# A change to a kernel

A Trainium2 kernel in Tile. Each change is traced through the code before it is run; then its result is given, and at the end why.

## The inputs

The reference program's inputs, by name, type and shape:

~~~text
x: float32 [12500, 256]
src: int32 [200000]
dst: int32 [200000]
L0_gnn_W_pre: float32 [256, 256]
L0_gnn_b_pre: float32 [256]
L0_gnn_W1: float32 [256, 256]
L0_gnn_b1: float32 [256]
L0_gnn_W2: float32 [256, 256]
L0_gnn_b2: float32 [256]
L0_gnn_W_post: float32 [256, 256]
L0_gnn_b_post: float32 [256]
L1_gnn_weight: float32 [256, 256]
L1_gnn_attn_l: float32 [4, 64]
L1_gnn_attn_r: float32 [4, 64]
~~~

## The kernel

This version passes the check below. Parts that the changes do not touch are left out, as marked.

~~~python
from contextlib import ExitStack
import concourse.bass as bass
import concourse.tile as tile
from concourse import mybir
from concourse._compat import with_exitstack
from concourse.masks import make_identity
F32 = mybir.dt.float32
BF16 = mybir.dt.bfloat16
I32 = mybir.dt.int32
AF = mybir.ActivationFunctionType
ALU = mybir.AluOpType
AX = mybir.AxisListType
PSUM = bass.MemoryType.PSUM
DRAM = bass.MemoryType.DRAM
P = 128
# ... lines 16 to 18 left out
def general_path(
# ... lines 20 to 24 left out
    w_pre: bass.AP,
    b_pre: bass.AP,
    w1: bass.AP,
    b1: bass.AP,
# ... lines 29 to 36 left out
):
    nc = tc.nc
    N, D = x.shape
    (E,) = src.shape
    H, C = attn_l.shape
    KC = D // P
    WT = 2
    WN = WT * P
    NW = -(-N // WN)
    NT = NW * WT
    ET = -(-E // P)
    EG = -(-ET // P)
    U = -(-E // (NW * P)) + 2
    assert EG * P >= ET + U and N <= E and D == H * C
    DA = D + 2 * H
    const = ctx.enter_context(tc.tile_pool(name="const", bufs=1))
    work = ctx.enter_context(tc.tile_pool(name="work", bufs=2))
    psum = ctx.enter_context(tc.tile_pool(name="psum", bufs=2, space=PSUM))
    dram = ctx.enter_context(tc.tile_pool(name="dram", bufs=1, space=DRAM))
# ... lines 56 to 58 left out
    ident = const.tile([P, P], F32, name="ident")
    make_identity(nc, ident)
    iota_n = const.tile([P, WN], F32, name="iota_n")
    nc.gpsimd.iota(iota_n, pattern=[[1, WN]], base=0, channel_multiplier=0,
# ... lines 63 to 69 left out
    dinv = const.tile([P, NT], F32, name="dinv")
# ... lines 71 to 80 left out
    with tc.tile_pool(name="prep", bufs=1) as prep:
# ... lines 82 to 98 left out
        wp = load_w(w_pre, "wp")
        bp = const.tile([P, KC], F32, name="bp")
        nc.scalar.dma_start(bp, b_pre.rearrange("(k p) -> p k", p=P))
        wa = load_w(w1, "wa")
# ... lines 103 to 105 left out
        nc.scalar.activation(src_f, src_r, AF.Copy)
        for g0 in range(0, EG, 4):
            g1 = min(g0 + 4, EG)
            for f, t in ((dst_f, dst_t), (src_f, src_t)):
                pt = psum.tile([P, 4, P], F32, name="pt")
                for g in range(g0, g1):
                    nc.tensor.transpose(pt[:, g - g0, :], f[:, g, :], ident)
                nc.vector.tensor_copy(t[:, g0 * P:g1 * P],
                                      pt[:, :g1 - g0, :].rearrange("p a b -> p (a b)"))
        nc.vector.tensor_copy(dst_i, dst_t[:, :NT])
        nc.vector.tensor_scalar(al_i, src_t[:, :NT], float(DA // H), float(D // H),
                                op0=ALU.mult, op1=ALU.add)
# ... lines 118 to 120 left out
        nc.vector.scalar_tensor_tensor(real, dst_f, float(NOWHERE), dst_f,
                                       op0=ALU.is_lt, op1=ALU.mult)
# ... lines 123 to 125 left out
        nc.gpsimd.iota(lo, pattern=[[0, EG], [WN, NW]], base=0, channel_multiplier=0,
                       allow_small_or_imprecise_dtypes=True)
        number = prep.tile([P, EG, NW], F32, name="number")
        nc.gpsimd.iota(number, pattern=[[P, EG], [0, NW]], base=0, channel_multiplier=1,
                       allow_small_or_imprecise_dtypes=True)
        may = prep.tile([P, EG, NW], F32, name="may")
        nc.vector.tensor_tensor(may, t_max[:, :, None].to_broadcast([P, EG, NW]), lo, ALU.is_ge)
        nc.vector.tensor_scalar(lo, lo, float(WN - 1), None, op0=ALU.add)
        below = prep.tile([P, EG, NW], F32, name="below")
        nc.vector.tensor_tensor(below, t_min[:, :, None].to_broadcast([P, EG, NW]), lo, ALU.is_le)
        nc.vector.tensor_mul(may, may, below)
        ends = prep.tile([P, EG, NW], F32, name="ends")
        nc.vector.scalar_tensor_tensor(ends, number, 1.0, may, op0=ALU.add, op1=ALU.mult)
        nc.vector.scalar_tensor_tensor(number, number, -float(NOWHERE), may,
                                       op0=ALU.add, op1=ALU.mult)
        both = prep.tile([P, 2, NW], F32, name="both")
        nc.vector.tensor_reduce(both[:, 0, :], number.rearrange("p g w -> p w g"), AX.X, ALU.min)
        nc.vector.tensor_reduce(both[:, 1, :], ends.rearrange("p g w -> p w g"), AX.X, ALU.max)
        col = prep.tile([NW, 2], F32, name="col")
        for i, op in ((0, ALU.min), (1, ALU.max)):
            pb = psum.tile([NW, P], F32, name="pt")
            nc.tensor.transpose(pb, both[:, i, :], ident)
# ... lines 148 to 150 left out
        for i in range(2):
            pc = psum.tile([1, NW], F32, name="pm")
            nc.tensor.transpose(pc, col[:, i:i + 1], ident[:NW, :NW])
            nc.vector.tensor_copy(bounds[:, i, :], pc)
    with tc.tile_pool(name="deg", bufs=1) as deg:
# ... lines 156 to 169 left out
        for t0 in range(0, ET, B):
# ... lines 171 to 173 left out
            for v, hot, m in ((place, hot_p, P), (tile_of, hot_t, NT)):
                nc.vector.tensor_tensor(hot[:, :n, :],
                                        v[:, t0:t0 + n, None].to_broadcast([P, n, m]),
                                        iota_b[:, None, :m].to_broadcast([P, n, m]), ALU.is_equal)
# ... lines 178 to 182 left out
        nc.vector.reciprocal(dinv, root)
    def load_x(w, name):
        t = work.tile([P, WT, D], F32, name=name, bufs=3)
        n0, n1 = w * WN, min((w + 1) * WN, N)
        k, r = divmod(n1 - n0, P)
        if k < WT:
            nc.vector.memset(t[:, k:, :], 0.0)
        if k:
            nc.sync.dma_start(t[:, :k, :],
                              x[n0:n0 + k * P, :].rearrange("(c p) d -> p c d", p=P))
        if r:
            nc.sync.dma_start(t[:r, k, :], x[n0 + k * P:n1, :])
        return t
    def normed(v):
        stats = work.tile([P, WT, 6], F32, name="stats")
        mv = work.tile([P, WT, 2], F32, name="mv")
        for c in range(WT):
            nc.vector.bn_stats(stats[:, c, :], v[:, c, :])
            nc.vector.bn_aggr(mv[:, c, :], stats[:, c, :])
        dev = work.tile([P, WT], F32, name="dev")
        nc.scalar.activation(dev, mv[:, :, 1], AF.Sqrt, bias=eps)
        nc.vector.reciprocal(dev, dev)
        h = work.tile([P, WT, D], F32, name="h")
        for c in range(WT):
            nc.vector.tensor_scalar(h[:, c, :], v[:, c, :], mv[:, c, 0:1], dev[:, c:c + 1],
                                    op0=ALU.subtract, op1=ALU.mult)
        return h
    def relu_turned(h):
        pt = psum.tile([P, KC, WT, P], F32, name="pt")
        for k in range(KC):
            for c in range(WT):
                nc.tensor.transpose(pt[:, k, c, :], h[:, c, k * P:(k + 1) * P], ident)
# ... lines 215 to 221 left out
    def to_table(ht, w_sb, w, table):
        for c in range(WT):
# ... lines 224 to 226 left out
            nc.vector.tensor_scalar(rows[:, t, :], po, dinv[:, t:t + 1], None, op0=ALU.mult)
        nc.gpsimd.dma_start(table[w * WN:(w + 1) * WN, :].rearrange("(c p) d -> p c d", p=P),
                            rows[:, w * WT:(w + 1) * WT, :])
    def add_edges(table):
        with tc.tile_pool(name="edges", bufs=2) as ep:
# ... lines 232 to 238 left out
                    to = ep.tile([P, U], F32, name="to")
# ... lines 240 to 258 left out
    def received(w, bias):
        h = work.tile([P, WT, D], F32, name="h")
        for c in range(WT):
            t = w * WT + c
            nc.vector.scalar_tensor_tensor(h[:, c, :], rows[:, t, :], dinv[:, t:t + 1], bias,
                                           op0=ALU.mult, op1=ALU.add)
        return h
    for w in range(NW):
        ht = relu_turned(normed(load_x(w, "xt")))
        pm = psum.tile([P, KC, WN], F32, name="pm")
        for m in range(KC):
            for k in range(KC):
                nc.tensor.matmul(pm[:, m, :], wp[:, k, m * P:(m + 1) * P], ht[:, k, :],
                                 start=(k == 0), stop=(k == KC - 1))
        h1 = work.tile([P, KC, WN], F32, name="h1")
        for m in range(KC):
            nc.scalar.activation(h1[:, m, :], pm[:, m, :], AF.Identity, bias=bp[:, m:m + 1])
        to_table(h1, wa, w, table1)
    wb = load_w(w2, "wb")
    b1r = load_row(b1, "b1r")
# ... lines 279 to 293 left out
    for w in range(NW):
        xb = load_x(w, "xt")
# ... lines 296 to 304 left out
        for c in range(WT):
            pm = psum.tile([P, DA], F32, name="pm")
            times(ht, wg, c, pm)
            nc.scalar.activation(got[:, c, :], pm, AF.Copy)
        nc.sync.dma_start(table3[w * WN:(w + 1) * WN, :].rearrange("(c p) d -> p c d", p=P), got)
    G = 7
    left = table3[:].rearrange("n (a h) -> (n a) h", h=H)
    with tc.tile_pool(name="att", bufs=2) as ap:
        for t0 in range(0, NT, G):
# ... lines 314 to 325 left out
            nc.vector.scalar_tensor_tensor(s[:, :g, :], s[:, :g, :], SLOPE, s[:, :g, :],
                                           op0=ALU.mult, op1=ALU.max)
            m = ap.tile([P, G], F32, name="m")
            nc.vector.tensor_reduce(m[:, :g], s[:, :g, :], AX.X, ALU.max)
            nc.vector.tensor_sub(s[:, :g, :], s[:, :g, :],
                                 m[:, :g, None].to_broadcast([P, g, H]))
# ... lines 332 to 334 left out
            nc.vector.tensor_mul(s[:, :g, :], s[:, :g, :],
                                 m[:, :g, None].to_broadcast([P, g, H]))
            res = ap.tile([P, G, D], F32, name="res", bufs=3)
            for j in range(g):
                part = ap.tile([P, H, C], F32, name="part")
                nc.vector.tensor_mul(part, xa[:, j, :D].rearrange("p (h c) -> p h c", h=H),
                                     s[:, j, :, None].to_broadcast([P, H, C]))
                mix = ap.tile([P, C], F32, name="mix")
                nc.vector.tensor_reduce(mix, part.rearrange("p h c -> p c h"), AX.X, ALU.add)
                nc.vector.tensor_add(res[:, j, :].rearrange("p (h c) -> p h c", h=H),
                                     rows[:, t0 + j, :].rearrange("p (h c) -> p h c", h=H),
                                     mix[:, None, :].to_broadcast([P, H, C]))
# ... lines 347 to 353 left out
def fast_path(
# ... lines 355 to 360 left out
    w_pre: bass.AP,
    b_pre: bass.AP,
    w1: bass.AP,
    b1: bass.AP,
# ... lines 365 to 372 left out
):
    nc = tc.nc
    N, D = x.shape
    (E,) = src.shape
    H, C = attn_l.shape
    KC = D // P
    J = 14
    CE = J * P
    NCH = -(-E // CE)
    NT = -(-N // P)
    assert D == H * C
# ... lines 384 to 389 left out
    D1 = D + 4
    DA = D + 2 * H
    DR = D + H
    G = 7
    NG = NT // G
    assert NG * G == NT
    nj = [min(J, -(-(E - c * CE) // P)) for c in range(NCH)]
    complete = [min(max((M * c - LAG) // P, 0), NT) for c in range(NCH)] + [NT]
    assert NCH <= P and complete[NCH - 1] >= NT - 2
    const = ctx.enter_context(tc.tile_pool(name="fconst", bufs=1))
    dram = ctx.enter_context(tc.tile_pool(name="fdram", bufs=1, space=DRAM))
    table1 = dram.tile([NT * P, D1], F32, name="ftable1")
# ... lines 402 to 405 left out
    assert AC * J == NT and AC * CE <= E and XW < NT
# ... lines 407 to 410 left out
    roots = dram.tile([NT, P], F32, name="roots")
    ident = const.tile([P, P], F32, name="fident")
    make_identity(nc, ident)
    iota_w = const.tile([P, P], F32, name="iota_w")
    nc.gpsimd.iota(iota_w, pattern=[[1, P]], base=0, channel_multiplier=0,
# ... lines 416 to 423 left out
    dinv = const.tile([P, NT], F32, name="fdinv")
    dinv2 = const.tile([P, NT], F32, name="fdinv2")
    root_t = const.tile([NT, P], F32, name="root_t")
# ... lines 427 to 435 left out
    nc.gpsimd.iota(lane, pattern=[[0, 1]], base=0, channel_multiplier=1,
                   allow_small_or_imprecise_dtypes=True)
    wf = const.tile([P, KC, D], F32, name="wf")
    bb = const.tile([2, D], F32, name="bb")
    RAW = 4
    KR = RAW * J
    assert KR <= P and KR * P <= E
    lohi = dram.tile([2, KR, P], BF16, name="lohi")
    ring = ctx.enter_context(ExitStack())
    gp = ring.enter_context(tc.tile_pool(name="fgots", bufs=1))
    d_src = gp.tile([P, KR], F32, name="d_src")
    raw_mv = gp.tile([P, KR, 2], F32, name="raw_mv")
    raw_sc = gp.tile([P, KR], F32, name="raw_sc")
# ... lines 449 to 452 left out
    def new_got():
        return gp.tile([P, J, D1], F32, name="fgot", bufs=RAW + 1)
    raw = [new_got() for c in range(RAW)]
    def raw_stats(c):
# ... lines 457 to 460 left out
        k = slice(c * J, (c + 1) * J)
        nc.scalar.activation(raw_sc[:, k], raw_mv[:, k, 1], AF.Sqrt, bias=eps)
    def raw_ends(c, both):
        lo, hi = both[:, :CE], both[:NT, CE:2 * CE]
        for v, n, i in ((lo, P, 0), (hi, NT, 1)):
            nc.sync.dma_start(v, lohi[i, c * J:(c + 1) * J, :].rearrange(
# ... lines 467 to 470 left out
    def raw_sources(c, ends, m, new_psum):
        lo, hi = ends
        for j0 in range(0, J, 4):
            j1 = min(j0 + 4, J)
            e = slice(j0 * P, j1 * P)
# ... lines 476 to 478 left out
            nc.vector.scalar_tensor_tensor(m[:NT, e], hi[:, e], lane[:NT], pt,
                                           op0=ALU.is_equal, op1=ALU.mult)
# ... lines 481 to 485 left out
    def raw_scaled(c):
        k = slice(c * J, (c + 1) * J)
        nc.vector.reciprocal(raw_sc[:, k], raw_sc[:, k])
        nc.vector.tensor_mul(raw_sc[:, k], raw_sc[:, k], d_src[:, k])
        nc.vector.scalar_tensor_tensor(raw_mv[:, k, 0], raw_mv[:, k, 0], -1.0, raw_sc[:, k],
                                       op0=ALU.mult, op1=ALU.mult)
        nc.vector.tensor_copy(raw[c][:, :, D], d_src[:, k])
        for j in range(J):
            v = raw[c][:, j, :D]
            i = c * J + j
            nc.scalar.activation(v, v, AF.Relu, bias=raw_mv[:, i, 0:1], scale=raw_sc[:, i:i + 1])
    with tc.tile_pool(name="fprep", bufs=1) as prep:
        LB = 16
        R = 2 * LB
        NL = 2 * LAG + P
        L = 7
        c_of = [0, 28, 56, 84, 105, NCH]
        NPT = len(c_of) - 1
        CP = [c_of[k + 1] - c_of[k] for k in range(NPT)]
        Q = [n // L for n in CP]
        I = J * max(Q)
        BLOCK = 4 * max(CP)
        JB = [min(BLOCK // n, J) for n in CP]
        NA = NT * P // LB
        AW = [(n * M + NL) // LB + 2 for n in CP]
        AW = [n + n % 2 for n in AW]
        assert all(n % L == 0 for n in CP) and M % LB == 0 and max(AW) <= 256
        a_of = [max(M * c - LAG, 0) // LB for c in c_of[:-1]]
        w_of = [0] + [((M * c - LAG) // P) // G * G for c in c_of[1:-1]] + [NT]
        last = E - (NCH - 1) * CE
        edges = ExitStack()
        rows_p = edges.enter_context(tc.tile_pool(name="frows", bufs=1))
        def load_edges(e, pad, name):
            t = rows_p.tile([NCH, CE], I32, name=name)
            if last < CE:
                nc.vector.memset(t[:, last:], pad)
            some = (NCH - 1) // 16 * 16
            for c0, c1 in ((0, some), (some, NCH - 1)):
                nc.sync.dma_start(t[c0:c1, :],
                                  e[c0 * CE:c1 * CE].rearrange("(c e) -> c e", e=CE))
            nc.sync.dma_start(t[NCH - 1:NCH, :last], e[None, (NCH - 1) * CE:])
            return t
        early_t = rows_p.tile([KR, 5 * P], F32, name="early")
# ... lines 529 to 548 stand in the diff
            for k in range(fetched, min(fetched + n, KR)):
                c, j = divmod(k, J)
                nc.gpsimd.indirect_dma_start(
# ... lines 552 to 564 stand in the diff
            g = len(xs)
            n0, n1 = g * G * P, min((g + 1) * G * P, N)
# ... lines 567 to 573 stand in the diff
            nc.sync.dma_start(xt[:, :k, :D],
                              x[n0:n0 + k * P, :].rearrange("(c p) d -> p c d", p=P))
            if r:
                nc.sync.dma_start(xt[:r, k, :D], x[n0 + k * P:n1, :])
            xs.append(xt)
        for g in range(XB):
            load_x()
            if g == 1:
                src_r = load_edges(src, 0, "fsrc_r")
        def new_hot_n():
            return prep.tile([I, L * max(AW)], BF16, name="hot_n", bufs=2)
        zeros = new_hot_n()[:1, :512]
        nc.gpsimd.memset(zeros, 0.0)
        slide = prep.tile([P, 2 * I - 1], BF16, name="slide")
        nc.gpsimd.memset(slide, 0.0)
        nc.gpsimd.memset(slide[:, I - 1:I], 1.0)
        iota_r = prep.tile([P, R, BLOCK], BF16, name="iota_r")
        nc.gpsimd.iota(iota_r, pattern=[[1, R], [0, BLOCK]], base=0, channel_multiplier=0,
                       allow_small_or_imprecise_dtypes=True)
        perm = prep.tile([NCH, NPT, max(Q), L], F32, name="perm")
        nc.gpsimd.memset(perm, 0.0)
        for k in range(NPT):
            p = perm[:, k, :Q[k], :]
            nc.gpsimd.affine_select(out=p, in_=p, compare_op=ALU.not_equal, fill=1.0,
                                    base=-c_of[k], pattern=[[-L, Q[k]], [-1, L]],
                                    channel_multiplier=1)
        mean = prep.tile([NCH, 1], F32, name="fmean")
        nc.gpsimd.iota(mean, pattern=[[0, 1]], base=-LAG, channel_multiplier=M,
                       allow_small_or_imprecise_dtypes=True)
        nc.gpsimd.tensor_scalar(mean, mean, 0.0, None, op0=ALU.max)
        mean_i = prep.tile([NCH, 1], I32, name="mean_i")
# ... lines 605 to 617 stand in the diff
        low = prep.tile([NCH, J], F32, name="low")
        nc.vector.tensor_copy(low, low_i)
        near = rows_p.tile([NCH, CE], F32, name="near_f")
        nc.vector.tensor_tensor(near.rearrange("c (j e) -> c j e", e=P),
                                dst_r.rearrange("c (j e) -> c j e", e=P),
                                low[:, :, None].to_broadcast([NCH, J, P]), ALU.subtract)
        by_kq = prep.tile([NCH, NPT, max(Q)], F32, name="by_kq")
        nc.vector.tensor_reduce(by_kq, perm, AX.X, ALU.add)
        by_kl = prep.tile([NCH, NPT, L], F32, name="by_kl")
        nc.vector.tensor_reduce(by_kl, perm.rearrange("c k q l -> c k l q"), AX.X, ALU.add)
        low_q = [prep.tile([NCH, J, q], F32, name=f"low_q{k}") for k, q in enumerate(Q)]
        for k, q in enumerate(Q):
            nc.gpsimd.tensor_mul(low_q[k], low[:, :, None].to_broadcast([NCH, J, q]),
                                 by_kq[:, k, None, :q].to_broadcast([NCH, J, q]))
        iota_a = prep.tile([I, L, max(AW)], BF16, name="iota_a")
        nc.gpsimd.iota(iota_a, pattern=[[0, L], [1, max(AW)]], base=0, channel_multiplier=0,
                       allow_small_or_imprecise_dtypes=True)
        base = prep.tile([NCH, 1], F32, name="base")
        nc.vector.tensor_copy(base, dst_r[:, 0:1])
        nc.vector.tensor_scalar(mean_i, mean_i, ~(P - 1), None, op0=ALU.bitwise_and)
        fetch(2)
# ... lines 639 to 641 left out
        mv = prep.tile([P, NT, 2], F32, name="fmv")
        sc = prep.tile([P, NT], F32, name="fsc")
        nb = prep.tile([P, NT], F32, name="fnb")
        def offsets():
            off = prep.tile([NCH, 1], F32, name="off")
            nc.gpsimd.tensor_copy(off, mean_i)
            nc.gpsimd.tensor_scalar(off, off, float(P * NT), None, op0=ALU.min)
            nc.gpsimd.tensor_sub(off, base, off)
            ok = prep.tile([NCH, 2], F32, name="ok")
            nc.gpsimd.tensor_sub(keeps[:, 1:2], mean, base)
            nc.gpsimd.tensor_scalar(keeps[:, 0:1], keeps[:, 1:2], 0.0, None, op0=ALU.is_le)
            nc.gpsimd.tensor_scalar(keeps[:, 1:2], keeps[:, 1:2], float(NL), float(P), op0=ALU.add,
                                    op1=ALU.min)
            nc.gpsimd.tensor_scalar(ok[:, 0:1], off, 0.0, None, op0=ALU.is_ge)
            nc.gpsimd.tensor_scalar(ok[:, 1:2], off, float(OFF), None, op0=ALU.is_le)
            for i in range(2):
                nc.gpsimd.tensor_mul(keeps[:, 0:1], keeps[:, 0:1], ok[:, i:i + 1])
            nc.gpsimd.tensor_scalar(off, off, 0.0, float(OFF), op0=ALU.max, op1=ALU.min)
            return off
        with tc.tile_pool(name="wpsum", bufs=2, space=PSUM) as psum:
            wpt = prep.tile([P, KC, D], F32, name="wpt")
            for k in range(KC):
                pt = psum.tile([P, D], F32, name="fw")
                for i in range(KC):
                    nc.tensor.transpose(pt[:, i * P:(i + 1) * P], wp[:, i, k * P:(k + 1) * P],
                                        ident)
                nc.scalar.activation(wpt[:, k, :], pt, AF.Copy)
            for i in range(KC):
                pw = psum.tile([P, D], F32, name="fw")
                for k in range(KC):
                    nc.tensor.matmul(pw, wpt[:, k, i * P:(i + 1) * P], wa[:, k, :],
                                     start=(k == 0), stop=(k == KC - 1))
                nc.scalar.activation(wf[:, i, :], pw, AF.Copy)
            pw = psum.tile([P, D], F32, name="fw")
            for k in range(KC):
                nc.tensor.matmul(pw[:1, :], bp[:, k:k + 1], wa[:, k, :], start=(k == 0),
                                 stop=(k == KC - 1))
            nc.scalar.activation(bb[:1, :], pw[:1, :], AF.Copy)
        with tc.tile_pool(name="fpsum", bufs=2, space=PSUM) as psum, \
                tc.tile_pool(name="cpsum", bufs=1, space=PSUM) as cpsum:
            AB = -(-NA // 512)
            count = [cpsum.tile([R, 512], F32, name=f"count{i}") for i in range(AB)]
            for i in range(AB):
                nc.tensor.matmul(count[i], zeros[:, :R], zeros, start=True, stop=False,
                                 skip_group_check=True)
            def turned(rows, t, copy):
                for j0 in range(0, J, 4):
                    n = min(4, J - j0)
                    pt = psum.tile([P, 4, NCH], F32, name="ft")
                    for j in range(j0, j0 + n):
                        nc.tensor.transpose(pt[:, j - j0, :], rows[:, j * P:(j + 1) * P],
                                            ident[:NCH, :NCH])
                    copy(t[:, j0:j0 + n, :], pt[:, :n, :])
            def by_act(o, i):
                nc.scalar.activation(o, i, AF.Copy)
# ... lines 697 to 699 left out
            for k, q in enumerate(Q):
                nc.tensor.matmul(pa[:J * q, k, :], low_q[k].rearrange("c j q -> c (j q)"),
                                 by_kl[:, k, :], start=True, stop=True)
                nc.scalar.activation(a_bf[:J * q, k, :], pa[:J * q, k, :], AF.Copy,
                                     scale=1.0 / LB, bias=-float(a_of[k]))
            def turn_to():
                to_f = dst_r.bitcast(F32)
                nc.vector.tensor_scalar(to_f, dst_r, base, None, op0=ALU.subtract)
                turned(to_f, to_t.rearrange("p c j -> p j c"), by_act)
            def turn_src():
                src_f = src_r.bitcast(F32)
                nc.scalar.activation(src_f, src_r, AF.Copy)
                turned(src_f, src_t.rearrange("p c j -> p j c"), by_act)
            flipped = set()
            def flip(g):
                if g not in flipped:
                    flipped.add(g)
                    nc.vector.reciprocal(sc[:, g * G:(g + 1) * G], sc[:, g * G:(g + 1) * G])
            def stats(g):
                w0 = g * G
                st = prep.tile([P, G, 6], F32, name="fstats", bufs=2)
                for i in range(G):
                    nc.vector.bn_stats(st[:, i, :], xs[g][:, i, :D])
                if g:
                    flip(g - 1)
                for i in range(G):
                    nc.vector.bn_aggr(mv[:, w0 + i, :], st[:, i, :])
                nc.scalar.activation(sc[:, w0:w0 + G], mv[:, w0:w0 + G, 1], AF.Sqrt, bias=eps)
            parts = {}
            def count_block(k, j0):
                m = min(JB[k], J - j0)
                n, q_n, rows = CP[k], Q[k], J * Q[k]
                hot = prep.tile([P, R * BLOCK], BF16, name="hot_r", bufs=2)
                hot = hot[:, :R * m * n].rearrange("p (r j c) -> p r j c", j=m, c=n)
                near = near_t[:, None, j0:j0 + m, c_of[k]:c_of[k + 1]]
                nc.vector.tensor_tensor(
                    hot, near.to_broadcast([P, R, m, n]),
                    iota_r[:, :, :m * n].rearrange("p r (j c) -> p r j c", c=n), ALU.is_equal)
                if j0 == 0:
                    parts[k] = cpsum.tile([I, R, L], F32, name="tiles", bufs=2)[:rows]
                for j in range(m):
                    for q in range(q_n):
                        i = (j0 + j) * q_n + q
                        nc.tensor.matmul(parts[k], slide[:, I - 1 - i:I - 1 - i + rows],
                                         hot[:, :, j, q * L:(q + 1) * L], start=(i == 0),
                                         stop=(i == rows - 1))
            def place(k):
                rows, aw = J * Q[k], AW[k]
                tiles = prep.tile([I, R, L], BF16, name="tiles_b", bufs=2)[:rows]
                nc.scalar.activation(tiles, parts[k], AF.Copy)
                hot = new_hot_n()
                hot = hot[:rows, :L * aw].rearrange("i (l a) -> i l a", a=aw)
                nc.vector.tensor_tensor(hot, a_bf[:rows, k, :, None].to_broadcast([rows, L, aw]),
                                        iota_a[:rows, :, :aw], ALU.is_equal)
                a0, a1 = a_of[k], min(a_of[k] + aw, NA)
                for i in range(a0 // 512, -(-a1 // 512)):
                    b0, b1 = max(a0, i * 512), min(a1, (i + 1) * 512)
                    for l in range(L):
                        nc.tensor.matmul(count[i][:, b0 - i * 512:b1 - i * 512], tiles[:, :, l],
                                         hot[:, l, b0 - a0:b1 - a0], start=False, stop=False,
# ... lines 760 to 769 stand in the diff
                        i, o = divmod(a, 512)
                        m = min(end - a, 512 - o)
                        by_act(cs[r0:r0 + R, a - a0:a - a0 + m], count[i][:, o:o + m])
                        a += m
                parts[k] = psum.tile([P, NT], F32, name="fdegs", bufs=1)
                cq = cs.rearrange("r (w q) -> r q w", q=BQ)
                for q in range(BQ):
                    nc.tensor.matmul(parts[k][:, :nw], sel[:, q, :], cq[:, q, :],
                                     start=(q == 0), stop=(q == BQ - 1))
            def norms(k):
                w0, w1 = w_of[k], w_of[k + 1]
                nc.scalar.activation(deg[:, w0:w1], parts[k][:, :w1 - w0], AF.Copy, bias=1.0)
# ... lines 782 to 803 stand in the diff
                    if both and i % 2:
                        nc.vector.tensor_scalar(h, h, sc[:, w:w + 1], nb[:, w:w + 1],
                                                op0=ALU.mult, op1=ALU.add)
                        nc.vector.tensor_scalar(h, h, 0.0, None, op0=ALU.max)
                    else:
                        nc.scalar.activation(h, h, AF.Relu, bias=nb[:, w:w + 1],
                                             scale=sc[:, w:w + 1])
                nc.sync.dma_start(
                    table1[g * G * P:(g + 1) * G * P, :].rearrange("(c p) d -> p c d", p=P), t)
            blocks = [(k, j0) for k in range(NPT) for j0 in range(0, J, JB[k])]
            stats(0)
            n_stats, due, late = 1, [], None
            def one_more():
                nonlocal n_stats
                if n_stats < len(xs):
                    stats(n_stats)
# ... lines 820 to 833 stand in the diff
                    due.append((s + 2, k - 1 if k and j0 == 0 else k))
# ... lines 835 to 841 stand in the diff
                    turn_src()
                    edges.close()
# ... lines 844 to 852 stand in the diff
            while n_stats < NG or due:
# ... lines 854 to 863 stand in the diff
            nc.vector.tensor_copy(parts_d[:, 1, :], rest)
            nc.vector.tensor_sub(rest, rest, parts_d[:, 1, :])
            nc.vector.tensor_copy(parts_d[:, 2, :], rest)
            raw_hots(lohi_0)
            raw_sources(0, lohi_0, iota_r.rearrange("p r b -> p (r b)").bitcast(F32),
                        lambda: psum.tile([P, 4 * P], F32, name="ft"))
            raw_scaled(0)
            nc.vector.reciprocal(dinv2, deg)
        edges.close()
        wpsum = ctx.enter_context(ExitStack())
        psum = wpsum.enter_context(tc.tile_pool(name="kpsum", bufs=1, space=PSUM))
        pk = psum.tile([1, 2, P], F32, name="ft")
        nc.tensor.transpose(pk[:, 0, :NCH], off, ident[:NCH, :NCH])
        nc.vector.tensor_copy(offs, pk[:, 0, :NCH])
        some = prep.tile([P, 1], F32, name="degs")
        nc.vector.tensor_reduce(some, deg, AX.X, ALU.add)
        nc.tensor.transpose(pk[:, 1, :], some, ident)
        nc.vector.tensor_reduce(counted, pk[:, 1, :], AX.X, ALU.add)
        nc.vector.tensor_scalar(counted, counted, float(E + NT * P), None, op0=ALU.is_equal)
        wide = prep.tile([NCH, P], F32, name="wide")
        nc.vector.tensor_copy(wide, base.to_broadcast([NCH, P]))
        pb = psum.tile([P, NCH], F32, name="fb")
        nc.tensor.matmul(pb, wide, ident[:NCH, :NCH], start=True, stop=True)
        nc.vector.tensor_copy(base_b, pb)
        nc.vector.tensor_scalar(row_i, base_b[:, :AC], lane, float(XW * P - 1), op0=ALU.add,
                                op1=ALU.min)
# ... lines 890 to 896 stand in the diff
    b2c = const.tile([P, KC], F32, name="fb2c")
    bob = const.tile([P, D], F32, name="fbob")
    wg = const.tile([P, KC, DA], F32, name="fwg")
    def check_chunks(work, psum):
        last = E - (NCH - 1) * CE
        far = work.tile([P, 2, NCH], F32, name="far2", bufs=1)
        nc.vector.tensor_reduce(far[:, 0, :], to_t, AX.X, ALU.min)
        c, (n, r) = NCH - 1, divmod(last, P)
        nc.vector.tensor_reduce(far[:, 1, :c], to_t[:, :c, :], AX.X, ALU.max)
        nc.vector.tensor_reduce(far[:, 1, c:], to_t[:, c, None, :n], AX.X, ALU.max)
        if r:
            nc.vector.tensor_tensor(far[:r, 1, c:], far[:r, 1, c:], to_t[:r, c, n:n + 1], ALU.max)
        pt = psum.tile([P, KC + 2, P], F32, name="fpt", bufs=1)
        for i in range(2):
            nc.tensor.transpose(pt[:NCH, i, :], far[:, i, :], ident)
        ends = work.tile([NCH, 2], F32, name="far_ends", bufs=1)
        nc.vector.tensor_reduce(ends[:, 0:1], pt[:NCH, 0, :], AX.X, ALU.min)
        nc.vector.tensor_reduce(ends[:, 1:2], pt[:NCH, 1, :], AX.X, ALU.max)
        nc.vector.tensor_scalar(ends[:, 0:1], ends[:, 0:1], 0.0, None, op0=ALU.is_ge)
        nc.vector.tensor_tensor(ends[:, 1:2], ends[:, 1:2], keeps[:, 1:2], ALU.is_lt)
        nc.vector.tensor_mul(ends[:, 0:1], ends[:, 0:1], ends[:, 1:2])
        nc.vector.tensor_mul(ends[:, 0:1], ends[:, 0:1], keeps[:, 0:1])
        nc.tensor.transpose(pt[:1, 2, :NCH], ends[:, 0:1], ident[:NCH, :NCH])
        kept = work.tile([1, 1], F32, name="n_kept", bufs=1)
        nc.vector.tensor_reduce(kept, pt[:1, 2, :NCH], AX.X, ALU.add)
        nc.vector.tensor_add(kept, kept, counted)
        nc.vector.tensor_scalar(bad_row, kept, -1.0, float(NCH + 1), op0=ALU.mult, op1=ALU.add)
    def first_chunk():
        n0 = (NT - TW) * P
        for i in range(TW):
            nc.vector.tensor_scalar(from_0[:, i, :], src_t[:, 0, :], float(n0 + i * P), None,
                                    op0=ALU.subtract)
        nc.vector.tensor_scalar(src_0, src_t[:, 0, :], n0 - 1, None, op0=ALU.min)
        nc.vector.tensor_scalar(to_0, from_0[:, 0, :], 0.0, float(NOWHERE), op0=ALU.is_ge,
# ... lines 931 to 936 stand in the diff
        nc.scalar.dma_start(bob, b_post.partition_broadcast(P))
        for i, a in enumerate((attn_r, attn_l)):
            ar = work.tile([P, D], F32, name="far", bufs=1)
            nc.scalar.dma_start(ar, a.rearrange("h c -> (h c)").partition_broadcast(P))
            for k in range(KC):
                prod = work.tile([P, H, C], F32, name="fprod", bufs=1)
                nc.vector.tensor_mul(prod.rearrange("p h c -> p (h c)"), wg[:, k, :D], ar)
                nc.vector.tensor_reduce(wg[:, k, D + i * H:D + (i + 1) * H], prod, AX.X,
                                        ALU.add)
    def convolve(ep, table, stride, width, ahead, with_sum, psum, prepare, finish, lacking=False,
                 raw=()):
        state = {"w": 0, "n": 0}
        due, taken = [], {}
        new_rows = [max(min(P, NT * P - P * w - BW), 0) for w in range(NT)]
        def at(t, step, fills=None, then=None):
            d = {"t": t, "n": state["n"], "step": step, "fills": fills, "then": then}
            state["n"] += 1
            due.append(d)
            return d
# ... lines 956 to 971 left out
            sbuf = work.tile([1, LW_BUF], F32, name="sbuf", bufs=2) if with_sum else None
# ... lines 973 to 979 left out
        def turn_sums(rows, i, v):
            for k in range(KC):
                nc.tensor.transpose(v["pt"][:, i * KC + k, :], rows[:, k * P:(k + 1) * P], ident)
            if with_sum:
                nc.tensor.transpose(v["ps"][:, i, :], rows[:, D:D + 1], ident)
        def new_turned(v):
            v["pt"] = psum.tile([P, 2 * KC, P], F32, name="fturn", bufs=1)
            if with_sum:
                v["ps"] = psum.tile([1, 2, P], F32, name="fsum", bufs=1)
        state["buf"], state["at"] = new_buf(), 0
        for n0 in range(0, BW, P):
# ... lines 991 to 994 left out
            if with_sum:
                nc.vector.tensor_copy(state["buf"][1][:, n0:n0 + n], v["ps"][:, 0, :n])
# ... lines 997 to 1007 left out
        def one_hots(h, to):
            n = to.shape[1]
            nc.vector.tensor_tensor(h, iota_p[:, None, :].to_broadcast([P, n, P]),
                                    to[:, :, None].to_broadcast([P, n, P]), ALU.is_equal)
# ... lines 1012 to 1020 left out
        def late_sums():
# ... lines 1022 to 1024 left out
            assert stride == TW * P
# ... lines 1026 to 1033 left out
            nc.scalar.activation(many, px, AF.Copy)
            return many, [load_rows((NT - TW + i) * P, P) for i in range(TW)]
        def close(c, acc, t):
            sb = work.tile([P, width], F32, name="fsums", bufs=3)
            nc.scalar.activation(sb, acc, AF.Copy)
# ... lines 1039 to 1045 left out
            def add(now):
                buf, sbuf = state["buf"]
                off = nc.values_load(offs[0:1, c:c + 1], engines=(mybir.EngineType.DVE,),
# ... lines 1049 to 1051 left out
                b = buf[:, :, at0:at0 + BW][:, :, bass.ds(off, P)]
                nc.vector.tensor_add(b, b, v["pt"][:, :KC, :])
                if with_sum:
                    b = sbuf[:, at0:at0 + BW][:, bass.ds(off, P)]
                    nc.vector.tensor_add(b, b, v["ps"][:, 0, :])
                shift(now)
            def shift(now):
# ... lines 1059 to 1065 left out
                if w + 1 < NT:
                    nxt, nxs, a = buf, sbuf, a + P
                    if a + BW > LW_BUF:
# ... lines 1069 to 1071 left out
                        else:
                            nc.scalar.activation(nxt[:, :, :BW - P], buf[:, :, a0:], AF.Copy)
                        if with_sum:
                            nc.scalar.activation(nxs[:, :BW - P], sbuf[:, a0:], AF.Copy)
                    new = slice(a + BW - P, a + BW)
# ... lines 1077 to 1080 left out
                    if with_sum:
                        if rows is None:
                            nc.vector.memset(nxs[:, new], 0.0)
                        else:
                            nc.vector.tensor_copy(nxs[:, new], v["ps"][:, 1, :])
# ... lines 1086 to 1114 left out
        assert KC == TW
# ... lines 1116 to 1146 left out
    def in_psum(psum, w, name, shape, other, other_shape, bufs=1):
        if w + 1 < NT:
            return psum.tile(shape, F32, name=name, bufs=1)
        return psum.tile(other_shape, F32, name=other, bufs=bufs)
    def fills(w, name):
        return name if w + 1 < NT else name + "_last"
    def prepare1(work, w):
        fs = work.tile([2, P], F32, name="fins", bufs=4)
        nc.sync.dma_start(fs[1:2, :], root_t[w:w + 1, :])
        return fs
    def finish1(work, psum, w, buf, sbuf, fs):
        nc.vector.tensor_copy(fs[:1, :], sbuf[:, :P])
        v = {}
        def d():
# ... lines 1161 to 1163 left out
            nc.tensor.matmul(po, fs, bb, start=False, stop=True)
        def e():
            o = work.tile([P, D], F32, name="fo", bufs=3)
            nc.scalar.activation(o, v["po"], AF.Relu, scale=dinv2[:, w:w + 1])
# ... lines 1168 to 1173 left out
    with tc.tile_pool(name="psum1", bufs=1, space=PSUM) as psum, \
            tc.tile_pool(name="edges1", bufs=1) as ep, \
            tc.tile_pool(name="fwork1", bufs=2) as work:
        convolve(ep, table1, D1, D + 1, 4, True, psum, lambda w: prepare1(work, w),
                 lambda w, b, s, pre, _: finish1(work, psum, w, b, s, pre), raw=raw)
    ring.close()
    ap = ctx.enter_context(tc.tile_pool(name="fatt", bufs=2))
# ... lines 1181 to 1183 left out
    assert J % G == 0 and FROM > XW + 2 and FROM + J < NT - LW
# ... lines 1185 to 1187 left out
    def prepare2(work, w):
        n = min(P, N - w * P)
        rb = work.tile([P, P], F32, name="rb", bufs=3)
        nc.sync.dma_start(rb, roots[w:w + 1, :].rearrange("a p -> (a p)").partition_broadcast(P))
# ... lines 1192 to 1196 left out
    def finish2(work, psum, w, buf, pre, bias):
# ... lines 1198 to 1205 left out
        def e():
            y = work.tile([P, KC, P], F32, name="fy", bufs=1)
            for m in range(KC):
                nc.vector.scalar_tensor_tensor(y[:, m, :], v["root"], b2c[:, m:m + 1],
                                               v["pz"][:, m, :], op0=ALU.mult, op1=ALU.add)
# ... lines 1211 to 1218 left out
        def g():
            x2 = v["x2"] = work.tile([P, D], F32, name="fx2", bufs=3)
            nc.vector.scalar_tensor_tensor(x2, v["po"], dinv[:, w:w + 1], v["x"],
                                           op0=ALU.mult, op1=ALU.add)
# ... lines 1223 to 1225 left out
            mv = v["mv"] = work.tile([P, 2], F32, name="mv2")
            nc.vector.bn_aggr(mv, st)
            v["sc"] = work.tile([P, 1], F32, name="sc2")
            nc.scalar.activation(v["sc"], mv[:, 1:2], AF.Sqrt, bias=eps)
        def h():
            nc.vector.reciprocal(v["sc"], v["sc"])
            v["nb"] = work.tile([P, 1], F32, name="nb2")
            nc.vector.scalar_tensor_tensor(v["nb"], v["mv"][:, 0:1], -1.0, v["sc"],
                                           op0=ALU.mult, op1=ALU.mult)
            v["h"] = work.tile([P, D], F32, name="h2")
            nc.scalar.activation(v["h"], v["x2"], AF.Relu, bias=v["nb"], scale=v["sc"])
        def i():
            pt = v["pt2"] = in_psum(psum, w, "fpt", [P, KC, P], "fturn", [P, 2 * KC, P])
            for k in range(KC):
                nc.tensor.transpose(pt[:, k, :], v["h"][:, k * P:(k + 1) * P], ident)
        def k():
            v["ht"] = work.tile([P, KC, P], F32, name="ht2")
            nc.scalar.activation(v["ht"], v["pt2"][:, :KC, :], AF.Copy)
# ... lines 1244 to 1250 left out
        def r():
# ... lines 1252 to 1255 left out
            nc.scalar.activation(xa[:, d0:], v["px"], AF.Copy)
# ... lines 1257 to 1265 left out
        if 0 <= t < J:
# ... lines 1267 to 1272 left out
            def copied():
                nc.scalar.activation(early[t // G][:, t % G, :], v["ends"], AF.Copy)
# ... lines 1275 to 1289 left out
    with tc.tile_pool(name="psum2", bufs=1, space=PSUM) as psum, \
            tc.tile_pool(name="fwork2", bufs=2) as work, \
            tc.tile_pool(name="edges2", bufs=1) as ep:
# ... lines 1293 to 1306 left out
    with tc.tile_pool(name="fmixes", bufs=2) as mp, \
            tc.tile_pool(name="apsum", bufs=1, space=PSUM) as psum:
# ... lines 1309 to 1316 left out
        assert G == 7 and J % G == 0
        def keep(g):
# ... lines 1319 to 1331 left out
        def ends_of(g):
# ... lines 1333 to 1339 left out
            for i in range(n):
# ... lines 1341 to 1346 left out
                nc.scalar.activation(xa[:, i, :], px, AF.Copy)
        def mix(g):
            (t0, n), xa, xr = groups[g], ends.pop(g)[:, :groups[g][1], :], kept.pop(g)
# ... lines 1350 to 1360 left out
            nc.vector.scalar_tensor_tensor(s, s, SLOPE, s, op0=ALU.mult, op1=ALU.max)
            m = mp.tile([P, G], F32, name="fm")[:, :n]
            nc.vector.tensor_reduce(m, s, AX.X, ALU.max)
            nc.vector.tensor_sub(s, s, m[:, :, None].to_broadcast([P, n, H]))
# ... lines 1365 to 1368 left out
            nc.vector.tensor_mul(share, s, m[:, :, None].to_broadcast([P, n, H]))
# ... lines 1370 to 1374 left out
            for v, o in ((near, 0), (far, h2)):
                nc.vector.tensor_mul(v.rearrange("p h g c -> p g h c"), xh[:, :, o:o + h2, :],
                                     share[:, :, o:o + h2, None].to_broadcast([P, n, h2, C]))
# ... lines 1378 to 1384 left out
            nc.vector.tensor_add(res.rearrange("p g (h c) -> p g h c", h=H),
                                 xr.rearrange("p g (h c) -> p g h c", h=H),
                                 mixed[:, :, None, :].to_broadcast([P, n, H, C]))
# ... lines 1388 to 1394 left out
        assert H == 4
        for g in range(len(groups) + 2):
            if g < len(groups):
                keep(g)
# ... lines 1399 to 1401 left out
def kernel_body(tc, *args):
    nc = tc.nc
    with tc.tile_pool(name="flag", bufs=1) as flag:
# ... lines 1405 to 1434 left out
~~~

## The check

Each version is built for the chip and then run in the instruction-level simulator with its race detector on. The run must end, and the outputs must be finite and agree with the reference within bounds. A version can fail by a data race, a semaphore race, a deadlock, NaN or inf, wrong values, a read of memory that it has not written, or a refusal by the build. The simulator fills memory that was never written with NaN and refuses most reads of bytes that still belong to an earlier tile. Tile gives a tile its slot at its first write; tiles of one tag take their slots in the order in which the code first writes them, while other ready work may be reordered; a deadlock over slots is found when the kernel is built. The race detector takes semaphore waits and drains, with what follows from them, as order. Queue order serves between TensorE's matmuls and transposes, except in the row-tile case below; on another engine it does not order a compute instruction's write after an earlier compute instruction's read, whatever the distance. It also counts as data races, when nothing orders them, two engines on one PSUM bank and 32-partition quadrant, reads included; two matmuls from different row tiles of one tiling mode into one bank and quadrant; and two Pool instructions in which different Q7 cores both read or both write the same 16 partitions, the cores being counted from each operand's start partition. A wait on an engine's compute instruction covers its earlier compute instructions. Most reads of SBUF or PSUM bytes last written under another tensor's name are refused, padding included.

## Change 1, to the kernel above

~~~diff
--- before.py
+++ after.py
@@ -529,20 +529,26 @@
         early_i = early_t.bitcast(I32)
         src_e, lo_e, hi_e = (early_i[:KR, i * P:(i + 1) * P] for i in range(3))
         nc.scalar.dma_start(src_e, src[:KR * P].rearrange("(t p) -> t p", p=P))
+        wp = prep.tile([P, KC, D], F32, name="fwp")
+        nc.scalar.dma_start(wp, w_pre.rearrange("(k p) n -> p k n", p=P))
+        wa = prep.tile([P, KC, D], F32, name="fwa")
+        nc.scalar.dma_start(wa, w1.rearrange("(k p) n -> p k n", p=P))
+        bp = prep.tile([P, KC], F32, name="fbp")
+        nc.scalar.dma_start(bp, b_pre.rearrange("(k p) -> p k", p=P))
+        nc.scalar.dma_start(bb[1:2, :], b1[None, :])
         dst_r = load_edges(dst, NOWHERE, "fdst_r")
         src_ef = early_t[:KR, 3 * P:4 * P]
-        nc.vector.tensor_copy(src_ef, src_e)
+        nc.scalar.activation(src_ef, src_e, AF.Copy)
         raw_i = prep.tile([P, KR], I32, name="raw_i")
         with tc.tile_pool(name="epsum", bufs=1, space=PSUM) as psum:
             pe = psum.tile([P, KR], F32, name="fe")
             nc.tensor.transpose(pe, src_ef, ident[:KR, :KR])
-            nc.vector.tensor_copy(raw_i, pe)
+            nc.scalar.activation(raw_i, pe, AF.Copy)
         early_b = early_t.bitcast(BF16)[:KR, 8 * P:10 * P].rearrange("t (i p) -> t i p", p=P)
         nc.vector.tensor_scalar(lo_e, src_e, P - 1, None, op0=ALU.bitwise_and)
         nc.vector.tensor_scalar(hi_e, src_e, P.bit_length() - 1, None, op0=ALU.arith_shift_right)
         nc.vector.tensor_copy(early_b[:, 0, :], lo_e)
         nc.vector.tensor_copy(early_b[:, 1, :], hi_e)
-        nc.scalar.dma_start(lohi.rearrange("i t p -> t i p"), early_b)
         fetched = 0
         def fetch(n):
             nonlocal fetched
@@ -552,13 +558,6 @@
                     out=raw[c][:, j, :D], out_offset=None, in_=x[:],
                     in_offset=bass.IndirectOffsetOnAxis(ap=raw_i[:, k:k + 1], axis=0))
             fetched = min(fetched + n, KR)
-        wp = prep.tile([P, KC, D], F32, name="fwp")
-        nc.scalar.dma_start(wp, w_pre.rearrange("(k p) n -> p k n", p=P))
-        wa = prep.tile([P, KC, D], F32, name="fwa")
-        nc.scalar.dma_start(wa, w1.rearrange("(k p) n -> p k n", p=P))
-        bp = prep.tile([P, KC], F32, name="fbp")
-        nc.scalar.dma_start(bp, b_pre.rearrange("(k p) -> p k", p=P))
-        nc.scalar.dma_start(bb[1:2, :], b1[None, :])
         xs = []
         XB, XM = 4, 3
         def load_x():
@@ -567,7 +566,6 @@
             low = g % (XB + XM) < XB
             pool = prep if low else more
             xt = pool.tile([P, G, D1], F32, name="fxt", bufs=XB if low else XM)
-            nc.gpsimd.memset(xt[:, :, D:], 0.0)
             k, r = divmod(n1 - n0, P)
             if k < G:
                 nc.gpsimd.memset(xt[:, k:, :], 0.0)
@@ -605,13 +603,18 @@
         nc.gpsimd.tensor_copy(mean_i, mean)
         fetch(4)
         sel = prep.tile([2 * R, P // LB, P], F32, name="sel")
-        def selects(r0, base, keep):
-            s = sel[r0:r0 + R]
-            nc.gpsimd.memset(s, 0.0)
-            nc.gpsimd.affine_select(out=s, in_=s, compare_op=ALU.not_equal, fill=1.0, base=base,
-                                    pattern=[[-LB, P // LB], [1, P]], channel_multiplier=-1)
-            nc.gpsimd.affine_select(out=s, in_=s, compare_op=ALU.is_ge, fill=0.0, base=keep[1],
-                                    pattern=[[0, P // LB], [0, P]], channel_multiplier=keep[0])
+        BQ = P // LB
+        cols = prep.tile([P, R * BLOCK], BF16, name="hot_r", bufs=2).bitcast(F32)
+        cols = cols[:, :BQ * 2 * R].rearrange("p (q r) -> p q r", q=BQ)
+        nc.vector.memset(cols, 0.0)
+        for r0 in (0, 2 * R - LB):
+            nc.vector.tensor_copy(cols[:, :, r0:r0 + LB], ident.rearrange("p (q r) -> p q r", q=BQ))
+        with tc.tile_pool(name="spsum", bufs=2, space=PSUM) as psum:
+            for q0 in range(0, BQ, 4):
+                ps = psum.tile([2 * R, 4, P], F32, name="fsel")
+                for q in range(4):
+                    nc.tensor.matmul(ps[:, q, :], cols[:, q0 + q, :], ident, start=True, stop=True)
+                nc.scalar.activation(sel[:, q0:q0 + 4, :], ps, AF.Copy)
         low_i = prep.tile([NCH, J], I32, name="low_i")
         nc.vector.tensor_scalar(low_i, dst_r.rearrange("c (j e) -> c j e", e=P)[:, :, 0],
                                 ~(LB - 1), None, op0=ALU.bitwise_and)
@@ -760,10 +763,9 @@
                                          skip_group_check=True)
                 w0, w1 = w_of[k], w_of[k + 1]
                 nw = w1 - w0
-                BQ = P // LB
                 cs = prep.tile([2 * R, nw * BQ], F32, name=f"counted{k}")
                 if w0 == 0:
-                    nc.gpsimd.memset(cs[R:, 0:1], 0.0)
+                    nc.vector.memset(cs[R:, 0:1], 0.0)
                 for r0, a0 in ((0, w0 * BQ), (R, w0 * BQ - 1)):
                     a, end = max(a0, 0), a0 + nw * BQ
                     while a < end:
@@ -782,22 +784,36 @@
                 nc.scalar.activation(root[:, w0:w1], deg[:, w0:w1], AF.Sqrt)
                 nc.vector.reciprocal(dinv[:, w0:w1], root[:, w0:w1])
                 to_scale.extend(range(w0 // G, w1 // G))
-            to_scale = []
-            def refill(g):
-                if XB + XM <= len(xs) < NG:
-                    assert len(xs) < g + XB + XM
-                    load_x()
-            def scale(both):
-                g = to_scale.pop(0)
-                t = xs[g]
-                ws = slice(g * G, (g + 1) * G)
-                flip(g)
-                if g:
-                    refill(g)
+            to_scale, scaled = [], 0
+            def make_scales():
+                nonlocal scaled
+                g0, g1 = scaled, min(n_stats - (n_stats < NG), len(to_scale) + done)
+                if g1 <= g0:
+                    return
+                for g in range(g0, g1):
+                    flip(g)
+                ws = slice(g0 * G, g1 * G)
                 nc.gpsimd.tensor_mul(sc[:, ws], sc[:, ws], dinv[:, ws])
                 nc.gpsimd.tensor_mul(nb[:, ws], mv[:, ws, 0], sc[:, ws])
                 nc.gpsimd.tensor_scalar(nb[:, ws], nb[:, ws], -1.0, None, op0=ALU.mult)
-                nc.gpsimd.tensor_copy(t[:, :, D], dinv[:, g * G:(g + 1) * G])
+                scaled = g1
+            done = 0
+            def refill(g):
+                n = len(xs)
+                if XB + XM <= n < NG and n + (n + 1 == NG) < g + XB + XM:
+                    load_x()
+            def scale(both):
+                nonlocal done
+                make_scales()
+                g = to_scale.pop(0)
+                done += 1
+                assert g < scaled
+                t = xs[g]
+                ws = slice(g * G, (g + 1) * G)
+                if g:
+                    refill(g)
+                nc.scalar.activation(t[:, :, D:], dinv[:, ws, None].to_broadcast([P, G, D1 - D]),
+                                     AF.Copy)
                 for i in range(G):
                     w = g * G + i
                     h = t[:, i, :D]
@@ -820,14 +836,13 @@
                     n_stats += 1
             for s, (k, j0) in enumerate(blocks):
                 count_block(k, j0)
-                if s in (1, 2):
-                    selects(*((0, 0, [-1, LB - 1]), (R, LB, [1, -LB]))[s - 1])
                 if to_scale and to_scale[0] + 1 < n_stats:
                     scale(False)
                 if s % 2 == 0:
                     one_more()
                 if due and due[0][0] <= s:
                     norms(due.pop(0)[1])
+                    make_scales()
                 if late is not None:
                     place(late)
                     late = None
@@ -835,7 +850,7 @@
                 if j0 + JB[k] >= J:
                     late = k
                 if s == 3:
-                    off = offsets()
+                    nc.scalar.dma_start(lohi.rearrange("i t p -> t i p"), early_b)
                 if s == 1:
                     turn_to()
                 if s == 2:
@@ -844,9 +859,8 @@
                     more = edges.enter_context(tc.tile_pool(name="fmore", bufs=1))
                     for g in range(XM):
                         load_x()
-                fetch(3)
+                fetch(2)
             place(late)
-            fetch(KR)
             lohi_0 = raw_ends(0, prep.tile([P, R * BLOCK], BF16, name="hot_r", bufs=2))
             raw_stats(0)
             due.append((len(blocks), late))
@@ -854,10 +868,13 @@
                 if to_scale and to_scale[0] + 1 < n_stats:
                     scale(False)
                 one_more()
+                fetch(2)
                 if due:
                     norms(due.pop(0)[1])
             while to_scale:
                 scale(True)
+            fetch(KR)
+            off = offsets()
             rest = prep.tile([P, NT], F32, name="fdeg2")
             nc.vector.tensor_copy(parts_d[:, 0, :], dinv)
             nc.vector.tensor_sub(rest, dinv, parts_d[:, 0, :])
@@ -890,7 +907,6 @@
         pr = psum.tile([NT, P], F32, name="fr")
         nc.tensor.transpose(pr, root, ident)
         nc.vector.tensor_copy(root_t, pr)
-        nc.sync.dma_start(roots, root_t)
         wpsum.close()
     wb = const.tile([P, KC, D], F32, name="fwb")
     wo = const.tile([P, KC, D], F32, name="fwo")
@@ -931,6 +947,7 @@
                                 op1=ALU.mult)
         nc.vector.tensor_add(to_0, to_0, to_t[:, 0, :])
     def load_late(work):
+        nc.sync.dma_start(roots, root_t)
         for t, w in ((wb, w2), (wo, w_post), (wg[:, :, :D], w_gat)):
             nc.scalar.dma_start(t, w.rearrange("(k p) n -> p k n", p=P))
         nc.scalar.dma_start(b2c, b2.rearrange("(k p) -> p k", p=P))
~~~

### Trace

1. Inventory, in diff order.
   - Hunk 1: loads of `wp`, `wa`, `bp`, `bb[1:2]` move ahead of `load_edges(dst…)`; `src_ef` and `raw_i` are now written by ScalarE; the store of `early_b` to `lohi` is removed here.
   - Hunk 2: the old place of the weight loads goes.
   - Hunk 3: the memset of `xt[:, :, D:]` goes.
   - Hunk 4: `sel` is built by matmuls from `cols` (tag `hot_r`, bufs=2) through a new pool `spsum`, tag `fsel`.
   - Hunk 5: `cs[R:, 0:1]` is cleared by VectorE.
   - Hunk 6: `make_scales`, new counters `scaled` and `done`, a new `refill` test, and the tail columns of `xt` written by ScalarE.
   - Hunks 7 and 8: the `selects` calls go, `make_scales()` follows `norms`, and at `s == 3` the `lohi` store replaces `offsets()`.
   - Hunks 9 and 10: `fetch(2)` per block, `fetch(KR)` and `offsets()` after the last `scale`.
   - Hunks 11 and 12: the store `roots <- root_t` moves into `load_late`.

2. Hunk 1, operands. `nc.scalar.activation(raw_i, pe, AF.Copy)` reads PSUM and writes int32 SBUF. The Trainium skill's PSUM page lets ScalarE read PSUM in any dtype, and the values are whole node numbers. `src_ef` occupies columns 3P to 4P of `early`, clear of `src_e` at 0 to P. The transpose reads `src_ef` after the write under the same tile. `wp`, `wa` and `bp` are first read in `wpsum`, well below their loads.

3. Hunk 3 with 6: do the bytes `xt[:, :, D:]` have a writer before they are read? `bn_stats` and the Relu touch `:D` only. The store to `table1` takes all of `t`, but `nc.scalar.activation(t[:, :, D:], dinv[:, ws, None].to_broadcast([P, G, D1 - D]), AF.Copy)` precedes it and covers all 4 columns. Columns D+1 on now hold `dinv` instead of 0; `convolve` is called with width `D + 1`, so column D is the one it needs.

4. Hunk 4, values. LB=16, R=32, BQ=8. The old code had ones at i = 16q+p for rows p in 0..15, and for rows 32+p with p in 16..31 at i = 16q+p-16, which is rows 48..63. The new loop uses r0 = 0 and 2R-LB = 48, copying `ident[p, 16q+r]`. The product `cols.T @ ident` gives row r0+r a one at i = 16q+r. Both give the same matrix, and rows 16..47 come from the memset zeros.

5. Hunk 4, space. CP is 28, 28, 28, 21 and one more, so BLOCK is at least 112 and `hot_r` holds at least 1792 fp32 columns, against 8×64 = 512 used, all cleared by the memset. `ps` is 4×128×4 = 2048 bytes, one bank. Each of its four matmuls has `start=True`; that clears bits but not data, and nothing accumulates across q. Two `fsel` slots serve two trips. Tag `hot_r`: `cols` is the first tile, block 0 the second, and block 1 waits for the eight matmuls, which depend on nothing later. No cycle arises.

6. Hunk 5: VectorE memset at start partition 32 for 32 partitions. The later copies by ScalarE write other partitions or other columns. Closed.

7. Hunk 6, counters. In the block loop `scale` runs only with `to_scale[0] + 1 < n_stats`. With g = `done`, `n_stats - 1 >= g + 1` and `len(to_scale) + done >= g + 1`, so `scaled >= g + 1` and the assertion holds. In the final `while to_scale`, n_stats is NG and the subtraction is 0. `flip` handles a group once, through `flipped`.

8. Hunk 6, slots. `refill` loads n at g with n < g+7: at g=1, n=7, reusing the slot of tile 0, whose accesses are already traced. At g=2, n=8 takes the slot of tile 1. The last n = NG-1 needs NG < g+7, hence g = NG-6. Scales may reach NG-3 while `n_stats` is NG-1, so that load comes and `while n_stats < NG or due` ends.

9. Hunks 9 and 10. `raw_stats(0)` needs 14 gathered rows. fetch(4), fetch(2) and two per block give more than 14 after five blocks, and k=0 alone has four. `fetch(KR)` finishes the rest. `offsets()` uses `mean_i`, `mean`, `base` and `keeps`; the first three are in `prep`, which is open until after `off` is transposed. Where `keeps` lives is left out.

10. Hunk 12: `root_t` is a `const` tile, and `roots` is read by `prepare2`. The call to `load_late` is left out; the same function loads `wb` and `wo`, which the second convolution needs.

11. Hunk 8, the lifetime of `early_b`. It is a view of `early_t = rows_p.tile([KR, 5 * P], F32, name="early")`, and `rows_p = edges.enter_context(tc.tile_pool(name="frows", bufs=1))`. The block loop runs s = 0, 1, 2, 3 (JB[0] is 4, so k=0 gives j0 = 0, 4, 8, 12). At s=2 it runs `turn_src()`, `edges.close()`, then opens `fmore` and calls `load_x()` three times. At s=3 it issues `nc.scalar.dma_start(lohi.rearrange("i t p -> t i p"), early_b)`. Formerly the store stood before the close.

12. Is the space reused? `frows` holds three tiles of CE×4 = 7168 bytes and `early` of 2560 bytes, 24064 in all. `fmore` holds three of 7×D1×4 bytes; with D = 256 that is 3×7280 = 21840. If `fmore` takes the freed range, it covers most of it, and `early_b`, the last 1024 bytes of `early`, very probably falls inside. The `x` loads then overwrite it.

13. Could something hold the range until the late store? A tile's release depends on its accessors, so a release collected after all tracing could wait for the store, and no cycle would follow. But the pool is closed in program order before this accessor exists, and no printed line extends `early`. `raw_ends` would then read `lohi` filled from a read of `fxt` bytes. The read itself comes first.

14. Weighing: steps 2 to 10 leave no failure. Step 11 is a read of a tile whose pool has closed and whose space the next pool takes. The likeliest first symptom is a refused read of another tile's bytes. A build refusal, or a release that waits and lets it pass, remains possible.

Verdict before the run: it reads memory that it has not written, or goes out of bounds (chance of passing: 17 in 100).

### Result

The version passed the check.

## Why change 1 passed

A near version read memory that it had not written, or went out of bounds:

~~~text
RuntimeError: Attempt to read data for sbuf tensor fxt_714 (id: 96) accessed memory that's potentially conflicting with
  - fxt_149 (line 568, 
~~~

From that version to this one:

~~~diff
--- before.py
+++ after.py
@@ -567,6 +567,4 @@
             pool = prep if low else more
             xt = pool.tile([P, G, D1], F32, name="fxt", bufs=XB if low else XM)
-            if g < XB + XM:
-                nc.gpsimd.memset(xt[:, :, D:], 0.0)
             k, r = divmod(n1 - n0, P)
             if k < G:
@@ -802,6 +800,6 @@
             done = 0
             def refill(g):
-                if XB + XM <= len(xs) < NG:
-                    assert len(xs) < g + XB + XM
+                n = len(xs)
+                if XB + XM <= n < NG and n + (n + 1 == NG) < g + XB + XM:
                     load_x()
             def scale(both):
@@ -815,5 +813,6 @@
                 if g:
                     refill(g)
-                nc.scalar.activation(t[:, :, D], dinv[:, ws], AF.Copy)
+                nc.scalar.activation(t[:, :, D:], dinv[:, ws, None].to_broadcast([P, G, D1 - D]),
+                                     AF.Copy)
                 for i in range(G):
                     w = g * G + i
~~~

The place most open to doubt is the removed `nc.gpsimd.memset(xt[:, :, D:], 0.0)`. The store to `table1` sends all of `t`, so columns D to D1-1 need a writer on every tile. That writer is now `nc.scalar.activation(t[:, :, D:], dinv[:, ws, None].to_broadcast([P, G, D1 - D]), AF.Copy)`, four columns traced before the store.

The near version cleared only tiles with `g < XB + XM` and later wrote column D alone. A tile in a reused slot then sent three columns still holding an earlier tile's bytes, which fits `fxt_714` against `fxt_149`. The message does not name the read, but every other printed read of these tiles stays within `:D`, which the loads fill, so it is the `table1` store. The changed `refill` test only moves the last load one scale later and writes none of these columns. The rule, that bytes last written under another tensor's name are refused, comes from the stated check and the message.

The other risk is the `lohi` store at `s == 3`, traced after `edges.close()` at `s == 2`. Tile generates releases after tracing, and each depends on all of its tile's accessors. So the `fmore` loads that need this space most likely wait for the late store. The store needs only earlier work, so no cycle forms. No run isolates this.

On a chip. No chip run of this version is shown, and a pass in the simulator leaves that open.

The trace in hindsight. Step 13 went wrong. It named the right mechanism, "a release collected after all tracing could wait for the store, and no cycle would follow", then dropped it because "the pool is closed in program order before this accessor exists". That assumed that closing a pool frees bytes at that point of the trace. The store's operand `early_b` is still a view of `early_t`, so it counts among that tile's accessors, and the store stands before any use of the `fmore` tiles by ScalarE. The forecast of a refused read rested on this and on the overlap of step 12, whose "The `x` loads then overwrite it" falls with it.

Step 12 also miscounts: `[:KR, 8 * P:10 * P]` in bf16 is 256 columns, 512 bytes, not 1024. Its overlap was never derived, since no printed line fixes the layout.

Step 3 closed the near version's fault correctly, with the deciding line. The counts of steps 4, 5, 8 and 9 hold.

To carry over. When a change drops the clear of padding columns in recycled tiles, check that a later write covers every column that a whole-tile store sends. When an access moves past a Tile pool's close, count it among the accessors its release waits for, then look for a cycle.
